# A change to a kernel

A Trainium2 kernel in Tile. Each change is traced through the code before it is run; then its result is given, and at the end why.

## The inputs

From the reference program:

~~~python
kernel_name = 'mk_conv_attn_hybrid_d4_conv_nhwc96_1f976d'
~~~

The reference program's inputs, by name, type and shape:

~~~text
x: float32 [4, 64, 64, 96]
L0_conv_in_proj_w: float32 [384, 96]
L0_conv_conv_w: float32 [192, 1, 3, 3]
L0_conv_conv_b: float32 [192]
L0_conv_x_proj_weight: float32 [4, 38, 192]
L0_conv_dt_projs_weight: float32 [4, 192, 6]
L0_conv_dt_projs_bias: float32 [4, 192]
L0_conv_A_logs: float32 [768, 16]
L0_conv_Ds: float32 [768]
L0_conv_out_norm_w: float32 [192]
L0_conv_out_norm_b: float32 [192]
L0_conv_out_proj_w: float32 [96, 192]
L1_conv_in_proj_w: float32 [768, 192]
L1_conv_conv_w: float32 [384, 1, 3, 3]
L1_conv_conv_b: float32 [384]
L1_conv_x_proj_w: float32 [4, 44, 384]
L1_conv_dt_w: float32 [4, 384, 12]
L1_conv_dt_b: float32 [4, 384]
L1_conv_A_logs: float32 [1536, 16]
L1_conv_Ds: float32 [1536]
L1_conv_out_norm_w: float32 [384]
L1_conv_out_norm_b: float32 [384]
L1_conv_out_proj_w: float32 [192, 384]
L2_attn_Wqkv: float32 [96, 288]
L2_attn_bqkv: float32 [288]
L2_attn_Wff: float32 [96, 96]
L2_attn_bff: float32 [96]
L2_ffn_W1: float32 [384, 96]
L2_ffn_b1: float32 [384]
L2_ffn_W2: float32 [96, 384]
L2_ffn_b2: float32 [96]
L3_attn_Wqkv: float32 [96, 288]
L3_attn_bqkv: float32 [288]
L3_attn_Wff: float32 [96, 96]
L3_attn_bff: float32 [96]
L3_ffn_W1: float32 [384, 96]
L3_ffn_b1: float32 [384]
L3_ffn_W2: float32 [96, 384]
L3_ffn_b2: float32 [96]
~~~

## The kernel

This version passes the check below. Parts that the changes do not touch are left out, as marked.

~~~python
from contextlib import ExitStack
import concourse.bass as bass
import concourse.tile as tile
from concourse import mybir
F32 = mybir.dt.float32
F16 = mybir.dt.float16
F8 = mybir.dt.float8e5
AF = mybir.ActivationFunctionType
ALU = mybir.AluOpType
AX = mybir.AxisListType
PSUM = bass.MemoryType.PSUM
DRAM = bass.MemoryType.DRAM
NB, HH, WW, CH = 4, 64, 64, 96
# ... lines 14 to 45 stand in the diff
        def load(name, shape):
            t = pool.tile(list(shape), F32, name=f"{cfg.pre}_{name}", tag=name)
# ... lines 48 to 112 stand in the diff
                    )
# ... lines 114 to 120 stand in the diff
                        nc.tensor.matmul(
                            pc[:, :n].rearrange("p (r w) -> p r w", w=W),
                            self.diag[:, c, t, :],
                            pad[:, r0 + dy : r0 + dy + r, dx : dx + W],
# ... lines 125 to 286 stand in the diff
                    nc.tensor.matmul(pm[:, :n], self.mean_w, yv[:, c, :], start=(c == 0), stop=(c == C - 1))
                for c in range(C):
                    nc.vector.tensor_tensor(yv[:, c, :], yv[:, c, :], pm[:, :n], ALU.subtract)
                sq = wp.tile([P, C, 512], F32, name=f"sq_{nm}", tag="sq")
                nc.scalar.activation(sq[:, :, :n], yv, AF.Square)
                pv = ps.tile([P, 512], F32, name=f"pv_{nm}", tag="pv")
                for c in range(C):
                    nc.tensor.matmul(pv[:, :n], self.mean_w, sq[:, c, :n], start=(c == 0), stop=(c == C - 1))
                rs = wp.tile([P, 512], F32, name=f"rs_{nm}", tag="rs")
                nc.scalar.activation(rs[:, :n], pv[:, :n], AF.Sqrt, bias=self.eps)
                nc.vector.reciprocal(rs[:, :n], rs[:, :n])
# ... lines 298 to 385 stand in the diff
    with ExitStack() as ctx:
        w = {k[3:]: v for k, v in ins.items() if k.startswith("l1_")}
        blk = Block(tc, ctx, cfg, w, ident, dram)
        cp = ctx.enter_context(tc.tile_pool(name="l1c", bufs=1))
        cst = {}
        for name in ("fw", "fh_re", "fh_im", "ih_re", "ih_im", "iw_re", "iw_im"):
            cst[name] = cp.tile(list(consts[name].shape), F32, name=f"c_{name}", tag=name)
            nc.sync.dma_start(out=cst[name], in_=consts[name])
        for b in range(NB):
            xin = blk.keep_tile("xin", (CH, 2, cfg.L), b)
            image = x0[b].rearrange("(h w) c -> w h c", w=WW)
            with (
                tc.tile_pool(name=f"ff{b}", bufs=1) as fp,
                tc.tile_pool(name=f"ffps{b}", bufs=2, space=PSUM) as fps,
            ):
                xw = fp.tile([WW, HH, CH], F32, name=f"xw_{b}", tag="xw")
                nc.sync.dma_start(out=xw, in_=image)
                z = fp.tile([HH, 2 * WF, CH], F32, name=f"z_{b}", tag="z")
                for c0 in range(0, CH, 6):
                    pz = fps.tile([HH, 6, 2 * WF], F32, name=f"pfz_{b}_{c0}", tag="pfz")
                    for i in range(6):
                        nc.tensor.matmul(pz[:, i, :], xw[:, :, c0 + i], cst["fw"], start=True, stop=True)
                    nc.any.tensor_copy(z[:, :, c0 : c0 + 6], pz.rearrange("p c k -> p k c"))
                for k0 in range(0, WF, 4):
                    nk = min(4, WF - k0)
                    px = fps.tile([CH, 4, 2, HH], F32, name=f"pfx_{b}_{k0}", tag="pfx")
                    for i in range(nk):
                        o = px[:, i, :, :].rearrange("p r h -> p (r h)")
                        nc.tensor.matmul(o, z[:, k0 + i, :], cst["fh_re"], start=True, stop=False)
                        nc.tensor.matmul(o, z[:, WF + k0 + i, :], cst["fh_im"], start=False, stop=True)
                    for r in range(2):
                        nc.any.tensor_copy(
# ... lines 418 to 427 stand in the diff
                    tc.tile_pool(name=f"f1ps{b}", bufs=2, space=PSUM) as ps,
# ... lines 429 to 446 stand in the diff
                                po[:, :m, :],
                            )
                        k0 += nk
                with (
                    tc.tile_pool(name=f"fi{b}", bufs=2) as ip,
                    tc.tile_pool(name=f"fips{b}", bufs=2, space=PSUM) as ips,
                ):
                    v = op.tile([WF, 2, HH, CH], F32, name=f"v_{b}", tag="v")
                    for c0 in range(0, CH, 4):
                        pv = ips.tile([WF, 4, 2, HH], F32, name=f"piv_{b}_{c0}", tag="piv")
                        for i in range(4):
                            o = pv[:, i, :, :].rearrange("p r h -> p (r h)")
                            nc.tensor.matmul(o, att[:, :, 0, c0 + i], cst["ih_re"], start=True, stop=False)
                            nc.tensor.matmul(o, att[:, :, 1, c0 + i], cst["ih_im"], start=False, stop=True)
                        for r in range(2):
                            nc.any.tensor_copy(
                                v[:, r, :, c0 : c0 + 4].rearrange("p h c -> p c h"), pv[:, :, r, :]
                            )
                    HC = 16
                    for h0 in range(0, HH, HC):
                        xr = ip.tile([WW, HC, CH], F32, name=f"xr1_{b}_{h0}", tag="xr1")
                        nc.sync.dma_start(out=xr, in_=image[:, h0 : h0 + HC, :])
                        for i0 in range(0, HC, 4):
                            po = ips.tile([WW, 4, CH], F32, name=f"pio_{b}_{h0}_{i0}", tag="pio")
# ... lines 471 to 489 left out
    nc.scalar.activation(s, s, AF.Sqrt, bias=eps, scale=1.0 / CH)
# ... lines 491 to 493 left out
def token_layers(tc, ins, consts, ident, x1, out):
    nc = tc.nc
    with ExitStack() as ctx:
        cp = ctx.enter_context(tc.tile_pool(name="tkc", bufs=1))
        eps = cp.tile([128, 1], F32, name="tk_eps", tag="eps")
# ... lines 499 to 532 left out
        wp = ctx.enter_context(tc.tile_pool(name="tkw", bufs=2))
        ps = ctx.enter_context(tc.tile_pool(name="tkps", bufs=2, space=PSUM))
        for b in range(NB):
            x = tp.tile([128, NT, CH], F32, name=f"tok_{b}", tag="tok")
            nc.sync.dma_start(out=x, in_=x1[b].rearrange("(p t) c -> p t c", t=NT))
            for ly, d in zip((2, 3), wts):
# ... lines 539 to 568 left out
                wo = wp.tile([CH + 1, CH], F32, name=f"wo_{nm}", tag="wo")
                nc.sync.dma_start(out=wo[CH : CH + 1, :], in_=d["bff"])
                nc.vector.tensor_copy(wo[:CH, :], pw)
                for g in range(NT // 4):
# ... lines 573 to 578 left out
                    po = ps.tile([128, 4, CH], F32, name=f"pao_{nm}_{g}", tag="po")
# ... lines 580 to 583 left out
                xn = layer_norm(nc, wp, x, eps, nm + "f")
                for g in range(NT // 4):
# ... lines 586 to 600 left out
                    po = ps.tile([128, 4, CH], F32, name=f"pfo_{nm}_{g}", tag="po")
# ... lines 602 to 621 left out
def build(tc, ins, consts, out):
    nc = tc.nc
    with (
        tc.tile_pool(name="const", bufs=1) as cp,
        tc.tile_pool(name="dram", bufs=1, space=DRAM) as dram,
    ):
        ident = cp.tile([128, 128], F32, name="ident", tag="ident")
        nc.sync.dma_start(out=ident, in_=consts["ident"])
        x0 = [dram.tile([LTOK, CH], F32, name=f"x0_{b}", tag=f"x0_{b}") for b in range(NB)]
# ... lines 631 to 633 left out
        token_layers(tc, ins, consts, ident, x1, out)
def _constants(np):
    n, k = np.arange(WW), np.arange(WF)
    aw = 2 * np.pi * (np.outer(n, k) % WW) / WW
    cw, sw = np.cos(aw), np.sin(aw)
    sw[:, 0] = sw[:, WF - 1] = 0.0
    ah = 2 * np.pi * (np.outer(n, n) % HH) / HH
    ch, sh = np.cos(ah), np.sin(ah)
    rw, rh = 1 / np.sqrt(WW), 1 / np.sqrt(HH)
    fold = np.where((k == 0) | (k == WF - 1), 1.0, 2.0)[:, None]
    g = np.arange(CH)
    c = {
        "ident": np.eye(128),
        "group": (g[:, None] // 3 == g[None, :] // 3) / 3.0,
        "head_mask": (g[:, None] // 16 == g[None, :] // 16) * 16**-0.5,
        "fw": np.concatenate([cw, -sw], 1) * rw,
        "fh_re": np.concatenate([ch, -sh], 1) * rh,
        "fh_im": np.concatenate([sh, ch], 1) * rh,
        "ih_re": np.concatenate([ch, sh], 1) * rh,
        "ih_im": np.concatenate([-sh, ch], 1) * rh,
        "iw_re": cw.T * fold * rw,
        "iw_im": -sw.T * fold * rw,
# ... lines 656 to 683 stand in the diff
def kernel(**inputs):
    import numpy as np
    import concourse.bacc as bacc
    from concourse.bass_utils import run_bass_kernel_spmd
    a = {k: np.asarray(v) for k, v in inputs.items()}
    data = {
        "x": a["x"].reshape(NB, LTOK, CH),
        "xT": a["x"].reshape(NB, LTOK, CH).transpose(0, 2, 1),
    }
    for cfg, pre, names in (
        (CFG0, "L0_conv_", ("x_proj_weight", "dt_projs_weight", "dt_projs_bias")),
        (CFG1, "L1_conv_", ("x_proj_w", "dt_w", "dt_b")),
    ):
        g = {k[len(pre) :]: v for k, v in a.items() if k.startswith(pre)}
        g.update({new: g[old] for new, old in zip(("x_proj", "dt_w", "dt_b"), names)})
        data.update({f"{cfg.pre}_{k}": v for k, v in _block_inputs(np, cfg, g).items()})
    for ly in (2, 3):
        at, ff = f"L{ly}_attn_", f"L{ly}_ffn_"
        data[f"l{ly}_wqkv"] = np.concatenate([a[at + "Wqkv"], a[at + "bqkv"][None]])
        data[f"l{ly}_wff"] = a[at + "Wff"]
        data[f"l{ly}_bff"] = a[at + "bff"][None]
        data[f"l{ly}_w1"] = a[ff + "W1"].T
# ... lines 706 to 709 left out
    arrays, ins, consts = {}, {}, {}
# ... lines 711 to 722 left out
~~~

## The check

Each version is built for the chip and then run in the instruction-level simulator with its race detector on. The run must end, and the outputs must be finite and agree with the reference within bounds. A version can fail by a data race, a semaphore race, a deadlock, NaN or inf, wrong values, a read of memory that it has not written, or a refusal by the build. The simulator fills memory that was never written with NaN and refuses most reads of bytes that still belong to an earlier tile. Tile gives a tile its slot at its first write; tiles of one tag take their slots in the order in which the code first writes them, while other ready work may be reordered; a deadlock over slots is found when the kernel is built.

## Change 1, to the kernel above

~~~diff
--- before.py
+++ after.py
@@ -14,32 +14,33 @@
 LTOK = HH * WW
 WF = WW // 2 + 1
 NST = 16
+C, P = 3, 128
 class Cfg:
-    def __init__(self, pre, P, C, KI, H, W, R, seg_len, sub_lens, rows, out_cols, eps):
+    def __init__(self, pre, NI, KI, H, W, R, seg_len, sub_len, rows, out_cols, eps):
         self.pre = pre
-        self.P, self.C, self.KI = P, C, KI
-        self.DI = P * C
+        self.NI, self.PI, self.KI = NI, P // NI, KI
+        self.DI = C * self.PI
         self.H, self.W, self.L = H, W, H * W
         self.R, self.M = R, R + 2 * NST
-        self.seg_len, self.sub_lens = seg_len, sub_lens
+        self.seg_len, self.sub_len = seg_len, sub_len
         self.nseg = self.L // seg_len
+        self.nsub = seg_len // sub_len
         self.rows = rows
         self.out_cols = out_cols
         self.eps = eps
-CFG0 = Cfg("l0", 96, 2, 1, HH, WW, 6, 1024, (512, 512), [8] * 8, None, 1e-5)
-CFG1 = Cfg("l1", 128, 3, 2, HH, WF, 12, 704, (384, 320), [13, 13, 13, 13, 12], (7, 7, 7, 6, 6), 1e-5)
-def columns(t, idx, cfg, wh, start, n):
-    a = t[:, idx, :]
-    if not wh:
-        return a[:, start : start + n].rearrange("p (a b) -> p a b", a=1)
-    w0, nw = start // cfg.H, n // cfg.H
-    return a.rearrange("p (h w) -> p w h", w=cfg.W)[:, w0 : w0 + nw, :]
+CFG0 = Cfg("l0", 2, 1, HH, WW, 6, 1024, 512, [8] * 8, None, 1e-5)
+CFG1 = Cfg("l1", 1, 2, HH, WF, 12, 704, 352, [13, 13, 13, 13, 12], (7, 7, 7, 6, 6), 1e-5)
+NBLK = 4
+def by_column(flat, cfg):
+    return flat.rearrange("p (h w) -> p w h", w=cfg.W)
+def by_row(flat, cfg):
+    return flat.rearrange("p (w h) -> p h w", h=cfg.H)
 def shaped(flat, like):
     return flat.rearrange("p (a b) -> p a b", a=like.shape[1])
 class Block:
     def __init__(self, tc, ctx, cfg, w, ident, dram):
         self.tc, self.nc, self.cfg, self.dram = tc, tc.nc, cfg, dram
-        nc, P, C = tc.nc, cfg.P, cfg.C
+        nc = tc.nc
         pool = ctx.enter_context(tc.tile_pool(name=cfg.pre + "w", bufs=1))
         self.keep = ctx.enter_context(tc.tile_pool(name=cfg.pre + "keep", bufs=1))
         self.ident = ident
@@ -48,65 +49,74 @@
             nc.sync.dma_start(out=t, in_=w[name])
             return t
         self.inw = load("inw", (CH, cfg.KI, 2 * cfg.DI))
-        self.xpw = load("xpw", (P, C, 2, 2 * cfg.M))
-        self.dtw = load("dtw", (cfg.R, 4, cfg.DI))
+        self.xpw = load("xpw", (P, C, 4, cfg.NI * cfg.M))
+        self.dtw = load("dtw", (cfg.NI * cfg.R, 4, C * P))
         self.dtb = load("dtb", (P, C, 4))
         self.conv_b = load("conv_b", (P, C))
         self.lnw = load("lnw", (P, C))
         self.lnb = load("lnb", (P, C))
         self.wo = load("wo", (P, C, w["wo"].shape[2]))
+        self.mean_w = load("mean_w", (P, P))
         convw = load("conv_w", (P, C, 9))
         alog = load("alog", (P, C, 4, NST))
         ds = load("ds", (P, C, 4))
         self.A = pool.tile([P, C, 4, NST], F32, name=cfg.pre + "_A", tag="A")
         nc.scalar.activation(self.A, alog, AF.Exp)
         nc.vector.tensor_scalar(self.A, self.A, -1.0, None, ALU.mult)
-        self.dsum = pool.tile([P, C], F32, name=cfg.pre + "_dsum", tag="dsum")
-        nc.vector.tensor_reduce(self.dsum, ds, AX.X, ALU.add)
+        dsum = pool.tile([P, C], F32, name=cfg.pre + "_dsum", tag="dsum")
+        nc.vector.tensor_reduce(dsum, ds, AX.X, ALU.add)
+        self.skip = pool.tile([P, C, P], F32, name=cfg.pre + "_skip", tag="skip")
         self.diag = pool.tile([P, C, 9, P], F32, name=cfg.pre + "_diag", tag="diag")
         for c in range(C):
+            nc.vector.tensor_scalar(self.skip[:, c, :], ident, dsum[:, c : c + 1], None, ALU.mult)
             for t in range(9):
                 nc.vector.tensor_scalar(
-                    self.diag[:, c, t, :], ident[:P, :P], convw[:, c, t : t + 1], None, ALU.mult
+                    self.diag[:, c, t, :], ident, convw[:, c, t : t + 1], None, ALU.mult
                 )
-        self.mean_w = pool.tile([P, P], F32, name=cfg.pre + "_meanw", tag="meanw")
-        nc.vector.memset(self.mean_w, 1.0 / cfg.DI)
         self.eps = pool.tile([P, 1], F32, name=cfg.pre + "_eps", tag="eps")
         nc.vector.memset(self.eps, cfg.eps)
-    def keep_tile(self, name, shape, b):
-        return self.keep.tile(list(shape), F32, name=f"{self.cfg.pre}_{name}_{b}", tag=name)
-    def project(self, b, xin):
+    def keep_tile(self, name, shape, g):
+        return self.keep.tile(list(shape), F32, name=f"{self.cfg.pre}_{name}_{g}", tag=name)
+    def dram_tile(self, name, shape, g):
+        pre = self.cfg.pre
+        return self.dram.tile(list(shape), F32, name=f"{pre}_{name}_{g}", tag=f"{pre}{name}")
+    def in_proj(self, out, half, c, xin, views):
+        nc, cfg = self.nc, self.cfg
+        col = half * cfg.DI + c * cfg.PI
+        for i in range(cfg.NI):
+            for ki in range(cfg.KI):
+                rhs = views(xin[i][:, ki, :])
+                o = out[i * cfg.PI : (i + 1) * cfg.PI, :]
+                nc.tensor.matmul(
+                    o if len(rhs.shape) == 2 else shaped(o, rhs),
+                    self.inw[:, ki, col : col + cfg.PI],
+                    rhs,
+                    start=(ki == 0),
+                    stop=(ki == cfg.KI - 1),
+                )
+    def project(self, g, xin):
         nc, tc, cfg = self.nc, self.tc, self.cfg
-        P, C, H, W = cfg.P, cfg.C, cfg.H, cfg.W
-        u = self.keep_tile("u", (P, C, cfg.L), b)
-        nmax = max(cfg.rows) * W
-        xd = [
-            self.dram.tile([2 * cfg.M, cfg.L], F32, name=f"{cfg.pre}_xd_{b}_{j}", tag=f"{cfg.pre}xd{j}")
-            for j in range(2)
-        ]
+        H, W, L, M, NI = cfg.H, cfg.W, cfg.L, cfg.M, cfg.NI
+        us = [self.dram_tile(f"u{j}", (P, C, L), g) for j in range(2)]
+        xd = [self.dram_tile(f"xd{k}", (NI, M, L), g) for k in range(4)]
         with (
-            tc.tile_pool(name=f"{cfg.pre}pad{b}", bufs=2) as padp,
-            tc.tile_pool(name=f"{cfg.pre}pj{b}", bufs=3) as stp,
-            tc.tile_pool(name=f"{cfg.pre}pjps{b}", bufs=2, space=PSUM) as ps,
+            tc.tile_pool(name=f"{cfg.pre}pad{g}", bufs=2) as padp,
+            tc.tile_pool(name=f"{cfg.pre}pju{g}", bufs=1) as up,
+            tc.tile_pool(name=f"{cfg.pre}pj{g}", bufs=2) as stp,
+            tc.tile_pool(name=f"{cfg.pre}pjps{g}", bufs=2, space=PSUM) as ps,
         ):
+            u = up.tile([P, C, L], F32, name=f"{cfg.pre}_uu_{g}", tag="uu")
             for c in range(C):
-                pad = padp.tile([P, H + 2, W + 2], F32, name=f"pad_{b}_{c}", tag="pad")
+                pad = padp.tile([P, H + 2, W + 2], F32, name=f"pad_{g}_{c}", tag="pad")
                 nc.gpsimd.memset(pad[:, 0, :], 0.0)
                 nc.gpsimd.memset(pad[:, H + 1, :], 0.0)
                 nc.gpsimd.memset(pad[:, 1 : H + 1, 0:1], 0.0)
                 nc.gpsimd.memset(pad[:, 1 : H + 1, W + 1 : W + 2], 0.0)
                 r0 = 0
                 for r in cfg.rows:
-                    pi = ps.tile([P, 512], F32, name=f"pi_{b}_{c}_{r0}", tag="pi")
+                    pi = ps.tile([P, 512], F32, name=f"pi_{g}_{c}_{r0}", tag="pi")
                     n = r * W
-                    for ki in range(cfg.KI):
-                        nc.tensor.matmul(
-                            pi[:, :n],
-                            self.inw[:, ki, c * P : (c + 1) * P],
-                            xin[:, ki, r0 * W : r0 * W + n],
-                            start=(ki == 0),
-                            stop=(ki == cfg.KI - 1),
-                        )
+                    self.in_proj(pi[:, :n], 0, c, xin, lambda t: t[:, r0 * W : r0 * W + n])
                     nc.vector.tensor_copy(
                         pad[:, 1 + r0 : 1 + r0 + r, 1 : 1 + W],
                         pi[:, :n].rearrange("p (r w) -> p r w", w=W),
@@ -114,7 +124,7 @@
                     r0 += r
                 r0 = 0
                 for r in cfg.rows:
-                    pc = ps.tile([P, 512], F32, name=f"pc_{b}_{c}_{r0}", tag="pc")
+                    pc = ps.tile([P, 512], F32, name=f"pc_{g}_{c}_{r0}", tag="pc")
                     n = r * W
                     for t in range(9):
                         dy, dx = divmod(t, 3)
@@ -125,162 +135,193 @@
                             start=(t == 0),
                             stop=(t == 8),
                         )
-                    last = nc.scalar.activation(
+                    nc.scalar.activation(
                         u[:, c, r0 * W : r0 * W + n], pc[:, :n], AF.Silu, bias=self.conv_b[:, c : c + 1]
                     )
                     r0 += r
-            with tc.issue_after(last.ins):
-                nc.scalar.preload_act_table_set("natural_log_exp_and_others")
+                nc.sync.dma_start(out=us[0][:, c, :], in_=u[:, c, :])
+            per = 2 if 2 * NI * M <= P else 1
+            n, S = cfg.sub_len, cfg.seg_len
             for j in range(2):
                 for s in range(cfg.nseg):
-                    stage = stp.tile([2 * cfg.M, cfg.seg_len], F32, name=f"xds_{b}_{j}_{s}", tag="xds")
-                    off = 0
-                    for n in cfg.sub_lens:
-                        px = ps.tile([2 * cfg.M, 512], F32, name=f"px_{b}_{j}_{s}_{off}", tag="px")
+                    seg = slice(s * S, (s + 1) * S)
+                    v = u[:, :, seg]
+                    if j == 1:
+                        v = stp.tile([P, C, S], F32, name=f"{cfg.pre}_ut_{g}_{s}", tag="ut")
                         for c in range(C):
-                            rhs = columns(u, c, cfg, j == 1, s * cfg.seg_len + off, n)
-                            nc.tensor.matmul(
-                                shaped(px[:, :n], rhs),
-                                self.xpw[:, c, j, :],
-                                rhs,
-                                start=(c == 0),
-                                stop=(c == C - 1),
+                            nc.gpsimd.tensor_copy(
+                                v[:, c, :].rearrange("p (w h) -> p w h", h=H),
+                                by_column(u[:, c, :], cfg)[:, s * S // H : (s + 1) * S // H, :],
                             )
-                        nc.vector.tensor_copy(stage[:, off : off + n], px[:, :n])
-                        off += n
-                    nc.sync.dma_start(
-                        out=xd[j][:, s * cfg.seg_len : (s + 1) * cfg.seg_len], in_=stage
-                    )
-        return u, xd
-    def scan(self, b, u, xd):
+                        nc.sync.dma_start(out=us[1][:, :, seg], in_=v)
+                    for k0 in range(0, 2, per):
+                        dirs = [j + 2 * (k0 + i) for i in range(per)]
+                        stage = stp.tile([per * NI * M, S], F32, name=f"xds_{g}_{j}_{k0}_{s}", tag="xds")
+                        for i in range(cfg.nsub):
+                            px = ps.tile([per * NI * M, 512], F32, name=f"px_{g}_{j}_{k0}_{s}_{i}", tag="px")
+                            for c in range(C):
+                                nc.tensor.matmul(
+                                    px[:, :n],
+                                    self.xpw[:, c, 2 * j + k0 : 2 * j + k0 + per, :].rearrange("p k m -> p (k m)"),
+                                    v[:, c, i * n : (i + 1) * n],
+                                    start=(c == 0),
+                                    stop=(c == C - 1),
+                                )
+                            nc.vector.tensor_copy(stage[:, i * n : (i + 1) * n], px[:, :n])
+                        for q, k in enumerate(dirs):
+                            nc.sync.dma_start(
+                                out=xd[k][:, :, seg].rearrange("i m l -> (i m) l"),
+                                in_=stage[q * NI * M : (q + 1) * NI * M, :],
+                            )
+        return us, xd
+    def scan(self, g, us, xd):
         nc, tc, cfg = self.nc, self.tc, self.cfg
-        P, C, S, R, M = cfg.P, cfg.C, cfg.seg_len, cfg.R, cfg.M
-        NG = 2
-        y = self.keep_tile("y", (P, C, cfg.L), b)
+        S, R, M, NI, PI = cfg.seg_len, cfg.R, cfg.M, cfg.NI, cfg.PI
+        n_sub, sub = cfg.nsub, cfg.sub_len
+        ys = [self.dram_tile(f"y{j}", (P, C, cfg.L), g) for j in range(2)]
         with (
-            tc.tile_pool(name=f"{cfg.pre}sd{b}", bufs=2) as dp,
-            tc.tile_pool(name=f"{cfg.pre}st{b}", bufs=1) as stp,
-            tc.tile_pool(name=f"{cfg.pre}sw{b}", bufs=4) as wp,
-            tc.tile_pool(name=f"{cfg.pre}sps{b}", bufs=1, space=PSUM) as ps,
+            tc.tile_pool(name=f"{cfg.pre}sd{g}", bufs=4) as dp,
+            tc.tile_pool(name=f"{cfg.pre}sb{g}", bufs=3) as bp,
+            tc.tile_pool(name=f"{cfg.pre}sy{g}", bufs=5) as yp,
+            tc.tile_pool(name=f"{cfg.pre}st{g}", bufs=2) as stp,
+            tc.tile_pool(name=f"{cfg.pre}sw{g}", bufs=3) as wp,
+            tc.tile_pool(name=f"{cfg.pre}sps{g}", bufs=2, space=PSUM) as ps,
         ):
             items = []
             for k in (0, 2, 1, 3):
                 order = range(cfg.nseg - 1, -1, -1) if k >= 2 else range(cfg.nseg)
                 items += [(k, s, i == 0, i == cfg.nseg - 1) for i, s in enumerate(order)]
-            def prepare(k, s):
-                wh, row, c0 = k % 2 == 1, (k // 2) * M, s * S
-                nm = f"{b}_{k}_{s}"
-                dts = dp.tile([R, S], F32, name=f"dts_{nm}", tag="dts")
-                nc.sync.dma_start(out=dts, in_=xd[k % 2][row : row + R, c0 : c0 + S])
-                got = []
-                for c in range(C):
-                    pd = ps.tile([P, 2, 512], F32, name=f"pd_{nm}_{c}", tag="pd", bufs=(8 - 2 * C) // 2)
-                    d = dp.tile([P, S], F32, name=f"delta_{nm}_{c}", tag=f"delta{c}")
-                    x = dp.tile([P, S], F32, name=f"du_{nm}_{c}", tag=f"du{c}")
-                    e = dp.tile([P, S], F32, name=f"e_{nm}_{c}", tag="e", bufs=1)
-                    bias = self.dtb[:, c, k : k + 1]
-                    off = 0
-                    for i, n in enumerate(cfg.sub_lens):
-                        p = pd[:, i, :n]
-                        nc.tensor.matmul(
-                            p,
-                            self.dtw[:, k, c * P : (c + 1) * P],
-                            dts[:, off : off + n],
-                            start=True,
-                            stop=True,
+            def subs(t):
+                return t.rearrange("p (b l) -> p b l", b=n_sub) if len(t.shape) == 2 else t[:, :, :sub]
+            def prepare(k, s, c):
+                c0 = s * S
+                nm = f"{g}_{k}_{s}_{c}"
+                if c == 0:
+                    self.dts = dp.tile([NI * R, S], F32, name=f"dts_{nm}", tag="dts", bufs=2)
+                    for i in range(NI):
+                        nc.sync.dma_start(
+                            out=self.dts[i * R : (i + 1) * R, :], in_=xd[k][i, 0:R, c0 : c0 + S]
                         )
-                        nc.scalar.activation(e[:, off : off + n], p, AF.Abs, bias=bias)
-                        nc.scalar.activation(d[:, off : off + n], p, AF.Relu, bias=bias)
-                        off += n
-                    nc.scalar.activation(e, e, AF.Exp, scale=-1.0)
-                    nc.vector.tensor_scalar(x, e, 1.0, 1.0, ALU.add, ALU.subtract)
-                    nc.gpsimd.tensor_tensor(x, e, x, ALU.subtract)
-                    nc.scalar.activation(e, e, AF.Ln, bias=1.0)
-                    nc.gpsimd.tensor_tensor(e, e, x, ALU.add)
-                    nc.gpsimd.tensor_tensor(d, d, e, ALU.add)
-                    uu = columns(u, c, cfg, wh, c0, S)
-                    nc.gpsimd.tensor_tensor(shaped(x, uu), shaped(d, uu), uu, ALU.mult)
-                    got.append((d, x))
-                return got
-            ready = prepare(*items[0][:2])
+                uu = dp.tile([P, S], F32, name=f"us_{nm}", tag="us", bufs=2)
+                nc.sync.dma_start(out=uu, in_=us[k % 2][:, c, c0 : c0 + S])
+                y = yp.tile([P, S], F32, name=f"y_{nm}", tag="y")
+                pd = ps.tile([P, n_sub, 512], F32, name=f"pd_{nm}", tag="pd", bufs=1)
+                for i in range(n_sub):
+                    nc.tensor.matmul(
+                        pd[:, i, :sub],
+                        self.dtw[:, k, c * P : (c + 1) * P],
+                        self.dts[:, i * sub : (i + 1) * sub],
+                        start=True,
+                        stop=True,
+                    )
+                d = dp.tile([P, S], F32, name=f"delta_{nm}", tag="delta")
+                nc.scalar.activation(subs(d), subs(pd), AF.Exp, bias=self.dtb[:, c, k : k + 1])
+                nc.scalar.activation(d, d, AF.Ln, bias=1.0)
+                x = dp.tile([P, S], F32, name=f"du_{nm}", tag="du")
+                nc.vector.tensor_tensor(x, d, uu, ALU.mult)
+                return d, x, uu, y
+            def broadcast(k, s, n, what):
+                t = bp.tile([P, 2, S], F32, name=f"bc{what}_{g}_{k}_{s}_{n}", tag=f"bc{what}")
+                r0 = R + what * NST + n
+                for i in range(NI):
+                    nc.sync.dma_start(
+                        out=t[i * PI : (i + 1) * PI],
+                        in_=xd[k][i : i + 1, r0 : r0 + 2, s * S : (s + 1) * S].to_broadcast([PI, 2, S]),
+                    )
+                return t
+            def finish(job):
+                h, cc, acc, first, stop, y, store = job
+                o = wp.tile([P, S], F32, name=f"hc_{store[0]}", tag="hc")
+                nc.vector.tensor_tensor(o, h, cc, ALU.mult)
+                for i in range(n_sub):
+                    nc.tensor.matmul(
+                        acc[:, i, :sub], self.ident, o[:, i * sub : (i + 1) * sub], start=first, stop=stop
+                    )
+                if stop:
+                    nc.scalar.copy(subs(y), subs(acc))
+                    if store[1] is not None:
+                        nc.sync.dma_start(out=store[1], in_=y)
+            ready = {c: prepare(*items[0][:2], c) for c in range(C)}
+            state, job = None, None
             for it, (k, s, first, last) in enumerate(items):
-                wh, rev, row, c0 = k % 2 == 1, k >= 2, (k // 2) * M, s * S
+                rev = k >= 2
                 step = -1 if rev else 1
-                nm = f"{b}_{k}_{s}"
+                now, ready = ready, {}
                 if first:
                     state = [
-                        stp.tile([P, NST], F32, name=f"state_{b}_{k}_{c}", tag=f"state{c}") for c in range(C)
+                        stp.tile([P, NST], F32, name=f"state_{g}_{k}_{c}", tag=f"state{c}") for c in range(C)
                     ]
-                now = ready
-                acc = [ps.tile([P, 2, 512], F32, name=f"acc_{nm}_{c}", tag=f"acc{c}") for c in range(C)]
-                for n in range(NST):
-                    if n == NST // 2 and it + 1 < len(items):
-                        ready = prepare(*items[it + 1][:2])
-                    if n % NG == 0:
-                        bc = []
-                        for what in range(2):
-                            t = dp.tile([P, NG, S], F32, name=f"bc{what}_{nm}_{n}", tag=f"bc{what}")
-                            r0 = row + R + what * NST + n
-                            nc.sync.dma_start(
-                                out=t,
-                                in_=xd[k % 2][r0 : r0 + NG, c0 : c0 + S]
-                                .rearrange("(o n) l -> o n l", o=1)
-                                .to_broadcast([P, NG, S]),
+                for n0 in range(0, NST, NBLK):
+                    end = n0 + NBLK == NST
+                    bcs = [[broadcast(k, s, n, w) for w in range(2)] for n in range(n0, n0 + NBLK, 2)]
+                    if k >= 2 and n0 == NBLK:
+                        before = [yp.tile([P, S], F32, name=f"yv_{g}_{k}_{s}_{c}", tag="yv", bufs=4) for c in range(C)]
+                        for c in range(C):
+                            nc.sync.dma_start(out=before[c], in_=ys[k % 2][:, c, s * S : (s + 1) * S])
+                    for c in range(C):
+                        delta, du, uu, y = now[c]
+                        acc = ps.tile([P, n_sub, 512], F32, name=f"acc_{g}_{k}_{s}_{n0}_{c}", tag="acc", bufs=1)
+                        adds = [(self.ident, y)] if n0 > 0 else []
+                        if n0 == 0 and k == 0:
+                            adds.append((self.skip[:, c, :], uu))
+                        if end and k >= 2:
+                            adds.append((self.ident, before[c]))
+                        for n in range(n0, n0 + NBLK):
+                            nm = f"{g}_{k}_{s}_{n}_{c}"
+                            b, cc = (t[:, n % 2, :] for t in bcs[(n - n0) // 2])
+                            a = ps.tile([P, S], F32, name=f"a_{nm}", tag="a")
+                            h = wp.tile([P, S], F32, name=f"h_{nm}", tag="h")
+                            st = state[c][:, n : n + 1]
+                            nc.scalar.activation(a, delta, AF.Exp, scale=self.A[:, c, k, n : n + 1])
+                            nc.gpsimd.tensor_tensor(h, du, b, ALU.mult)
+                            nc.vector.tensor_tensor_scan(
+                                h[:, ::step],
+                                a[:, ::step],
+                                h[:, ::step],
+                                0.0 if first else st,
+                                ALU.mult,
+                                ALU.add,
                             )
-                            bc.append(t)
-                    for c in range(C):
-                        delta, du = now[c]
-                        da = wp.tile([P, S], F32, name=f"da_{nm}_{n}_{c}", tag="da")
-                        h = wp.tile([P, S], F32, name=f"h_{nm}_{n}_{c}", tag="h")
-                        st = state[c][:, n : n + 1]
-                        nc.scalar.activation(da, delta, AF.Exp, scale=self.A[:, c, k, n : n + 1])
-                        nc.gpsimd.tensor_tensor(h, du, bc[0][:, n % NG, :], ALU.mult)
-                        nc.vector.tensor_tensor_scan(
-                            h[:, ::step],
-                            da[:, ::step],
-                            h[:, ::step],
-                            0.0 if first else st,
-                            ALU.mult,
-                            ALU.add,
-                        )
-                        if not last:
-                            nc.scalar.copy(st, h[:, 0:1] if rev else h[:, S - 1 : S])
-                        nc.vector.tensor_tensor(da, h, bc[1][:, n % NG, :], ALU.mult)
-                        off = 0
-                        for i, m in enumerate(cfg.sub_lens):
-                            nc.tensor.matmul(
-                                acc[c][:, i, :m],
-                                self.ident[:P, :P],
-                                da[:, off : off + m],
-                                start=(n == 0),
-                                stop=(n == NST - 1),
-                            )
-                            off += m
-                for c in range(C):
-                    off = 0
-                    for i, m in enumerate(cfg.sub_lens):
-                        yy = columns(y, c, cfg, wh, c0 + off, m)
-                        a = shaped(acc[c][:, i, :m], yy)
-                        if k == 0:
-                            uu = columns(u, c, cfg, wh, c0 + off, m)
-                            nc.vector.scalar_tensor_tensor(
-                                yy, uu, self.dsum[:, c : c + 1], a, ALU.mult, ALU.add
-                            )
-                        else:
-                            nc.vector.tensor_tensor(yy, yy, a, ALU.add)
-                        off += m
+                            if not last:
+                                nc.scalar.copy(st, h[:, 0:1] if rev else h[:, S - 1 : S])
+                            if job:
+                                finish(job)
+                            if n == n0:
+                                for j, (lhs, rhs) in enumerate(adds):
+                                    for i in range(n_sub):
+                                        nc.tensor.matmul(
+                                            acc[:, i, :sub], lhs, rhs[:, i * sub : (i + 1) * sub],
+                                            start=(j == 0), stop=False,
+                                        )
+                            stop = n == n0 + NBLK - 1
+                            to = ys[k % 2][:, c, s * S : (s + 1) * S] if end and stop else None
+                            job = (h, cc, acc, n == n0 and not adds, stop, y, (nm, to))
+                        if end and it + 1 < len(items):
+                            ready[c] = prepare(*items[it + 1][:2], c)
+            finish(job)
+        return ys
+    def merge(self, g, ys, pool):
+        nc, tc, cfg = self.nc, self.tc, self.cfg
+        y = pool.tile([P, C, cfg.L], F32, name=f"{cfg.pre}_y_{g}", tag="y")
+        with tc.tile_pool(name=f"{cfg.pre}mg{g}", bufs=2) as mp:
+            for c in range(C):
+                t = mp.tile([P, cfg.L], F32, name=f"{cfg.pre}_yc_{g}_{c}", tag="yc")
+                nc.sync.dma_start(out=y[:, c, :], in_=ys[0][:, c, :])
+                nc.sync.dma_start(out=t, in_=ys[1][:, c, :])
+                v = y[:, c, :].rearrange("p (h w) -> p h w", w=cfg.W)
+                eng = nc.gpsimd if c == C - 1 else nc.vector
+                eng.tensor_tensor(v, v, by_row(t, cfg), ALU.add)
         return y
-    def normalize(self, b, y):
+    def normalize(self, g, y):
         nc, tc, cfg = self.nc, self.tc, self.cfg
-        P, C = cfg.P, cfg.C
         with (
-            tc.tile_pool(name=f"{cfg.pre}ln{b}", bufs=2) as wp,
-            tc.tile_pool(name=f"{cfg.pre}lnps{b}", bufs=2, space=PSUM) as ps,
+            tc.tile_pool(name=f"{cfg.pre}ln{g}", bufs=2) as wp,
+            tc.tile_pool(name=f"{cfg.pre}lnps{g}", bufs=2, space=PSUM) as ps,
         ):
             start = 0
             for r in cfg.rows:
                 n = r * cfg.W
-                nm = f"{cfg.pre}_{b}_{start}"
+                nm = f"{cfg.pre}_{g}_{start}"
                 yv = y[:, :, start : start + n]
                 pm = ps.tile([P, 512], F32, name=f"pm_{nm}", tag="pm")
                 for c in range(C):
@@ -298,88 +339,100 @@
                 for c in range(C):
                     nc.gpsimd.tensor_tensor(yv[:, c, :], yv[:, c, :], rs[:, :n], ALU.mult)
                 start += n
-    def gate(self, wp, ps, b, xin, y, start, n, wh):
+    def gate(self, wp, ps, g, xin, y, start, n, wh):
         nc, cfg = self.nc, self.cfg
-        P, C = cfg.P, cfg.C
-        nm = f"{cfg.pre}_{b}_{start}"
+        nm = f"{cfg.pre}_{g}_{start}"
+        def view(t):
+            if not wh:
+                return t[:, start : start + n]
+            w0, nw = start // cfg.H, n // cfg.H
+            return by_column(t, cfg)[:, w0 : w0 + nw, :]
         t = wp.tile([P, C, 512], F32, name=f"gt_{nm}", tag="gt")
-        g = wp.tile([P, C, 512], F32, name=f"gz_{nm}", tag="gz")
+        gz = wp.tile([P, C, 512], F32, name=f"gz_{nm}", tag="gz")
         for c in range(C):
             pz = ps.tile([P, 512], F32, name=f"pz_{nm}_{c}", tag="pz")
-            for ki in range(cfg.KI):
-                rhs = columns(xin, ki, cfg, wh, start, n)
-                nc.tensor.matmul(
-                    shaped(pz[:, :n], rhs),
-                    self.inw[:, ki, cfg.DI + c * P : cfg.DI + (c + 1) * P],
-                    rhs,
-                    start=(ki == 0),
-                    stop=(ki == cfg.KI - 1),
-                )
-            nc.scalar.activation(g[:, c, :n], pz[:, :n], AF.Silu)
-            yv = columns(y, c, cfg, wh, start, n)
-            nc.vector.tensor_scalar(
-                shaped(t[:, c, :n], yv), yv, self.lnw[:, c : c + 1], self.lnb[:, c : c + 1], ALU.mult, ALU.add
-            )
-            nc.gpsimd.tensor_tensor(t[:, c, :n], t[:, c, :n], g[:, c, :n], ALU.mult)
+            self.in_proj(pz[:, :n], 1, c, xin, view)
+            nc.scalar.activation(gz[:, c, :n], pz[:, :n], AF.Silu)
+            yv = view(y[:, c, :])
+            o = t[:, c, :n] if len(yv.shape) == 2 else shaped(t[:, c, :n], yv)
+            nc.vector.tensor_scalar(o, yv, self.lnw[:, c : c + 1], self.lnb[:, c : c + 1], ALU.mult, ALU.add)
+            nc.gpsimd.tensor_tensor(t[:, c, :n], t[:, c, :n], gz[:, c, :n], ALU.mult)
         return t
 def layer0(tc, ins, consts, ident, dram, x0):
     nc = tc.nc
     cfg = CFG0
+    PI = cfg.PI
     with ExitStack() as ctx:
         w = {k[3:]: v for k, v in ins.items() if k.startswith("l0_")}
         blk = Block(tc, ctx, cfg, w, ident, dram)
         cp = ctx.enter_context(tc.tile_pool(name="l0c", bufs=1))
         grp = cp.tile([CH, CH], F32, name="grp", tag="grp")
         nc.sync.dma_start(out=grp, in_=consts["group"])
-        for b in range(NB):
-            xn = blk.keep_tile("xin", (CH, 1, LTOK), b)
-            nc.sync.dma_start(out=xn[:, 0, :], in_=ins["xT"][b])
+        for g in range(NB // cfg.NI):
+            stats = []
+            for i in range(cfg.NI):
+                gm = cp.tile([CH, 1], F32, name=f"gm_{g}_{i}", tag=f"gm{g}{i}")
+                rs = cp.tile([CH, 1], F32, name=f"grs_{g}_{i}", tag=f"grs{g}{i}")
+                stats.append((gm, rs))
+            def load(pool, i, first):
+                b = g * cfg.NI + i
+                xn = pool.tile([CH, 1, LTOK], F32, name=f"l0_xin_{b}_{first}", tag=f"xin{i}")
+                nc.sync.dma_start(out=xn[:, 0, :], in_=ins["xT"][b])
+                gm, rs = stats[i]
+                if first:
+                    with (
+                        tc.tile_pool(name=f"gn{b}", bufs=1) as gp,
+                        tc.tile_pool(name=f"gnps{b}", bufs=1, space=PSUM) as gps,
+                    ):
+                        st = gp.tile([CH, 8, 6], F32, name=f"gst_{b}", tag="gst")
+                        for q in range(8):
+                            nc.vector.bn_stats(st[:, q, :], xn[:, 0, q * 512 : (q + 1) * 512])
+                        mv = gp.tile([CH, 2], F32, name=f"gmv_{b}", tag="gmv")
+                        nc.vector.bn_aggr(mv, st.rearrange("p a b -> p (a b)"))
+                        pg = gps.tile([CH, 1], F32, name=f"pg_{b}", tag="pg")
+                        nc.tensor.matmul(pg, grp, mv[:, 0:1], start=True, stop=True)
+                        nc.vector.tensor_copy(gm, pg)
+                        dv = gp.tile([CH, 1], F32, name=f"gdv_{b}", tag="gdv")
+                        nc.vector.tensor_tensor(dv, mv[:, 0:1], gm, ALU.subtract)
+                        nc.vector.scalar_tensor_tensor(dv, dv, dv, mv[:, 1:2], ALU.mult, ALU.add)
+                        pv = gps.tile([CH, 1], F32, name=f"pgv_{b}", tag="pgv")
+                        nc.tensor.matmul(pv, grp, dv, start=True, stop=True)
+                        nc.scalar.activation(rs, pv, AF.Sqrt, bias=blk.eps[:CH])
+                        nc.vector.reciprocal(rs, rs)
+                nc.vector.tensor_scalar(xn[:, 0, :], xn[:, 0, :], gm, rs, ALU.subtract, ALU.mult)
+                return xn
+            with tc.tile_pool(name=f"l0x{g}", bufs=1) as xp:
+                us, xd = blk.project(g, [load(xp, i, True) for i in range(cfg.NI)])
+            ys = blk.scan(g, us, xd)
             with (
-                tc.tile_pool(name=f"gn{b}", bufs=1) as gp,
-                tc.tile_pool(name=f"gnps{b}", bufs=1, space=PSUM) as gps,
+                tc.tile_pool(name=f"l0y{g}", bufs=1) as yp,
+                tc.tile_pool(name=f"l0z{g}", bufs=1) as xp,
+                tc.tile_pool(name=f"f0{g}", bufs=2) as wp,
+                tc.tile_pool(name=f"f0ps{g}", bufs=2, space=PSUM) as ps,
             ):
-                st = gp.tile([CH, 8, 6], F32, name=f"gst_{b}", tag="gst")
-                for i in range(8):
-                    nc.vector.bn_stats(st[:, i, :], xn[:, 0, i * 512 : (i + 1) * 512])
-                mv = gp.tile([CH, 2], F32, name=f"gmv_{b}", tag="gmv")
-                nc.vector.bn_aggr(mv, st.rearrange("p a b -> p (a b)"))
-                pg = gps.tile([CH, 1], F32, name=f"pg_{b}", tag="pg")
-                nc.tensor.matmul(pg, grp, mv[:, 0:1], start=True, stop=True)
-                gm = gp.tile([CH, 1], F32, name=f"gm_{b}", tag="gm")
-                nc.vector.tensor_copy(gm, pg)
-                dv = gp.tile([CH, 1], F32, name=f"gdv_{b}", tag="gdv")
-                nc.vector.tensor_tensor(dv, mv[:, 0:1], gm, ALU.subtract)
-                nc.vector.scalar_tensor_tensor(dv, dv, dv, mv[:, 1:2], ALU.mult, ALU.add)
-                pv = gps.tile([CH, 1], F32, name=f"pgv_{b}", tag="pgv")
-                nc.tensor.matmul(pv, grp, dv, start=True, stop=True)
-                rs = gp.tile([CH, 1], F32, name=f"grs_{b}", tag="grs")
-                nc.scalar.activation(rs, pv, AF.Sqrt, bias=blk.eps)
-                nc.vector.reciprocal(rs, rs)
-                nc.vector.tensor_scalar(xn[:, 0, :], xn[:, 0, :], gm, rs, ALU.subtract, ALU.mult)
-            u, xd = blk.project(b, xn)
-            y = blk.scan(b, u, xd)
-            blk.normalize(b, y)
-            with (
-                tc.tile_pool(name=f"f0{b}", bufs=2) as wp,
-                tc.tile_pool(name=f"f0ps{b}", bufs=2, space=PSUM) as ps,
-            ):
-                for i in range(LTOK // 512):
-                    xr = wp.tile([128, 4, CH], F32, name=f"xr_{b}_{i}", tag="xr")
-                    tok = slice(i * 512, (i + 1) * 512)
-                    nc.sync.dma_start(out=xr, in_=ins["x"][b, tok, :].rearrange("(t p) c -> p t c", p=128))
-                    t = blk.gate(wp, ps, b, xn, y, i * 512, 512, False)
-                    po = ps.tile([128, 4, CH], F32, name=f"po_{b}_{i}", tag="po")
-                    for q in range(4):
-                        for c in range(cfg.C):
-                            nc.tensor.matmul(
-                                po[:, q, :],
-                                t[:, c, q * 128 : (q + 1) * 128],
-                                blk.wo[:, c, :],
-                                start=(c == 0),
-                                stop=(c == cfg.C - 1),
-                            )
-                    nc.vector.tensor_tensor(xr, xr, po, ALU.add)
-                    nc.sync.dma_start(out=x0[b][tok, :].rearrange("(t p) c -> p t c", p=128), in_=xr)
+                y = blk.merge(g, ys, yp)
+                blk.normalize(g, y)
+                xin = [load(xp, i, False) for i in range(cfg.NI)]
+                for q in range(LTOK // 512):
+                    tok = slice(q * 512, (q + 1) * 512)
+                    t = blk.gate(wp, ps, g, xin, y, q * 512, 512, False)
+                    for i in range(cfg.NI):
+                        b = g * cfg.NI + i
+                        half = slice(i * PI, (i + 1) * PI)
+                        xr = wp.tile([128, 4, CH], F32, name=f"xr_{b}_{q}", tag="xr")
+                        nc.sync.dma_start(out=xr, in_=ins["x"][b, tok, :].rearrange("(t p) c -> p t c", p=128))
+                        po = ps.tile([128, 4, CH], F32, name=f"po_{b}_{q}", tag="po")
+                        for m in range(4):
+                            for c in range(C):
+                                nc.tensor.matmul(
+                                    po[:, m, :],
+                                    t[half, c, m * 128 : (m + 1) * 128],
+                                    blk.wo[half, c, :],
+                                    start=(c == 0),
+                                    stop=(c == C - 1),
+                                )
+                        nc.vector.tensor_tensor(xr, xr, po, ALU.add)
+                        nc.sync.dma_start(out=x0[b][tok, :].rearrange("(t p) c -> p t c", p=128), in_=xr)
 def layer1(tc, ins, consts, ident, dram, x0, x1):
     nc = tc.nc
     cfg = CFG1
@@ -418,10 +471,14 @@
                             xin[:, r, :].rearrange("p (h w) -> p w h", w=WF)[:, k0 : k0 + nk, :],
                             px[:, :nk, r, :],
                         )
-            u, xd = blk.project(b, xin)
-            y = blk.scan(b, u, xd)
-            blk.normalize(b, y)
-            with tc.tile_pool(name=f"fo{b}", bufs=1) as op:
+            us, xd = blk.project(b, [xin])
+            ys = blk.scan(b, us, xd)
+            with (
+                tc.tile_pool(name=f"l1y{b}", bufs=1) as yp,
+                tc.tile_pool(name=f"fo{b}", bufs=1) as op,
+            ):
+                y = blk.merge(b, ys, yp)
+                blk.normalize(b, y)
                 att = op.tile([HH, WF, 2, CH], F32, name=f"att_{b}", tag="att")
                 with (
                     tc.tile_pool(name=f"f1{b}", bufs=2) as wp,
@@ -429,18 +486,18 @@
                 ):
                     k0 = 0
                     for nk in cfg.out_cols:
-                        t = blk.gate(wp, ps, b, xin, y, k0 * HH, nk * HH, True)
+                        t = blk.gate(wp, ps, b, [xin], y, k0 * HH, nk * HH, True)
                         for i0 in range(0, nk, 2):
                             m = min(2, nk - i0)
                             po = ps.tile([HH, 2, 2 * CH], F32, name=f"po1_{b}_{k0}_{i0}", tag="po")
                             for i in range(m):
-                                for c in range(cfg.C):
+                                for c in range(C):
                                     nc.tensor.matmul(
                                         po[:, i, :],
                                         t[:, c, (i0 + i) * HH : (i0 + i + 1) * HH],
                                         blk.wo[:, c, :],
                                         start=(c == 0),
-                                        stop=(c == cfg.C - 1),
+                                        stop=(c == C - 1),
                                     )
                             nc.any.tensor_copy(
                                 att[:, k0 + i0 : k0 + i0 + m, :, :].rearrange("p k r c -> p k (r c)"),
@@ -656,28 +713,37 @@
     }
     return {k: np.ascontiguousarray(v, np.float32) for k, v in c.items()}
 def _block_inputs(np, cfg, g):
-    P, C = cfg.P, cfg.C
+    NI, PI, M, R = cfg.NI, cfg.PI, cfg.M, cfg.R
     def chan(v):
-        return v.reshape(C, P).T
+        v = v.reshape((C, PI) + v.shape[1:])
+        v = v.transpose((1, 0) + tuple(range(2, v.ndim)))
+        return np.concatenate([v] * NI)
     def dirs(v):
-        v = v.reshape((4, C, P) + v.shape[1:])
-        return v.transpose((2, 1, 0) + tuple(range(3, v.ndim)))
+        v = v.reshape((4, cfg.DI) + v.shape[1:])
+        return chan(v.transpose((1, 0) + tuple(range(2, v.ndim))))
     inw = g["in_proj_w"].reshape(2 * cfg.DI, CH, cfg.KI).transpose(1, 2, 0)
-    xp = g["x_proj"]
-    xp = np.stack([np.concatenate([xp[0], xp[2]]), np.concatenate([xp[1], xp[3]])])
+    xp = np.zeros((P, C, 4, NI, M), np.float32)
+    dt = np.zeros((NI, R, 4, C, P), np.float32)
+    mean = np.zeros((P, P), np.float32)
+    for i in range(NI):
+        half = slice(i * PI, (i + 1) * PI)
+        xp[half, :, :, i] = g["x_proj"].reshape(4, M, C, PI).transpose(3, 2, 0, 1)
+        dt[i, :, :, :, half] = g["dt_w"].reshape(4, C, PI, R).transpose(3, 0, 1, 2)
+        mean[half, half] = 1.0 / cfg.DI
     wo = g["out_proj_w"]
     if cfg.KI == 2:
         wo = wo.reshape(CH, 2, cfg.DI).transpose(1, 0, 2).reshape(2 * CH, cfg.DI)
     return {
         "inw": inw,
-        "xpw": xp.reshape(2, 2 * cfg.M, C, P).transpose(3, 2, 0, 1),
-        "dtw": g["dt_w"].transpose(2, 0, 1),
+        "xpw": xp[:, :, [0, 2, 1, 3]].reshape(P, C, 4, NI * M),
+        "dtw": dt.reshape(NI * R, 4, C * P),
         "dtb": dirs(g["dt_b"].reshape(-1)),
-        "conv_w": g["conv_w"].reshape(C, P, 9).transpose(1, 0, 2),
+        "conv_w": chan(g["conv_w"].reshape(cfg.DI, 9)),
         "conv_b": chan(g["conv_b"]),
         "lnw": chan(g["out_norm_w"]),
         "lnb": chan(g["out_norm_b"]),
-        "wo": wo.T.reshape(C, P, -1).transpose(1, 0, 2),
+        "wo": chan(wo.T),
+        "mean_w": mean,
         "alog": dirs(g["A_logs"]),
         "ds": dirs(g["Ds"]),
     }
~~~

### Trace

1. Hunks in order.
 - Configuration: `P=128`, `C=3` for both layers. Layer 0 gets `NI=2`, `PI=64`, `DI=192`, M=38. Layer 1 gets `NI=1`, `PI=128`, `DI=384`, M=44. Sub-lengths are 512 and 352.
 - `Block`: new weight shapes, loaded `mean_w`, new `skip`, column helpers, `in_proj`.
 - `project`: u in pool `pju`, copies to DRAM `us`, four `xd` tensors, `ut` and `xds` stages, the table preload removed.
 - `scan`: new pools, tags `dts us delta du bc0 bc1 y yv state h hc`, PSUM tags `pd acc a`, deferred `finish`.
 - `merge`, `normalize`, `gate`; `layer0` by pairs of images; `layer1` call sites; `_block_inputs` packing.

2. Packing of weights. `chan` sends channel c*PI+p to partition p of chunk c and repeats it NI times. `in_proj` takes columns `half*DI + c*PI`, PI wide, the same map. `xp[half, :, :, i]` is (PI, C, 4, M), and the right side, transposed (3,2,0,1), has that shape. `dt[i, :, :, :, half]` is (R, 4, C, PI), matched by transpose (3,0,1,2). The order `[0, 2, 1, 3]` puts direction j+2(k0+q) at index 2j+k0+q: j=1, k0=0 gives indices 2 and 3, directions 1 and 3, which is `dirs`. `mean_w` holds 1/DI on diagonal blocks of PI, so each image is averaged over its own 192 channels. The packing agrees with its readers.

3. Operand legality of `in_proj`. For i=1 the output is `out[64:128, :]`, 64 columns of weight, K=96. The start partition 64 is a permitted column position. Could the second image's `start=True` destroy the first's sum? The Trainium skill's PSUM page says a first matmul clears the bank only in the quadrants it writes; partitions 0-63 and 64-127 are different quadrants. Closed. In layer 1 the two `ki` matmuls run as one group.

4. `project`, layer 0: 2*2*38=152 exceeds 128, so `per=1` and px has 76 rows; layer 1: 88 rows, `per=2`. Tags pi, pc, px times two are six banks. For j=1, s=3 the copy reads columns 48 to 64 of `by_column`, sixteen times 64 = 1024 elements, which fills `v[:, c, :]`; in layer 1 s=2 gives columns 22 to 33, 704 elements. All of `us[1]` and each `xd` segment is written before `scan` reads it. GpSimd touches only SBUF here.

5. PSUM in `scan`: pd takes two banks, acc two, and `a` [128, 1024] fp32 two banks times two slots: eight in all. Layer 1's `a` of 2816 bytes pads to two banks, also eight. ScalarE writes `a` in fp32; the scan has `a` from PSUM and `h` from SBUF, one PSUM tensor input. GpSimd's product uses SBUF only. `pd[:, i, :sub]` and `acc[:, i, :sub]` start on their own banks, so groups for i=0 and 1 do not share bits.

6. Accumulation, by hand. k=0, n0=0, c=0: `adds` holds the skip pair; at n=0 it writes both banks with start, and `first` is false for n=0's job. The job for n=3 has stop and copies acc to y at c=1's n=0, before c=1's acc is first written. At n0=4, c=0 `adds` reads y, already copied. At n0=12 the job's `to` is set and y goes to DRAM. k=2, n0=0: `adds` is empty, `first` is true at n=0, so finish starts the group. k=2, n0=12: y and then `before[c]`, loaded at n0=4, are added. k=1 has neither skip nor before. The last job is closed by `finish(job)` after the loop.

7. Is there a slot cycle on `us`, with `bufs=2` but three chunks? Opening: the load for c=2 needs c=0's tile, whose last reader for k=0 is the skip matmul at n0=0, c=0, later in the code. That matmul needs acc, `skip` and c=0's `uu`, none of which needs c=2's load. Other ready work may pass, so the skip runs and the slot frees. For item 1, c=2's load waits for that item's c=0 skip, which waits for the previous item's last finish, again independent of the c=2 load. No cycle.

8. Other tags. `delta` and `du` have four slots: three current plus one; `prepare(next, 1)` needs old c=0, whose four blocks are already issued. `y` has five slots and is first written only in the next item's first block. `bc` with three slots: a new block's second tile needs the old first tile, whose last finish is issued at n0+2 of c=2. `h` and `hc` with three hold current and deferred. `yv` has four with three per item; the next item's loads come after the old adds. `state` is written at each non-last segment and read at the next, the first using 0.0. All close.

9. Space, layer 0 scan per partition: dts 8, us 8, delta 16, du 16, bc 48, y 20, yv 16, h and hc 24 KiB, 156 in total; weights come to about 30 KiB, mainly diag 13.5 and dtw 6. About 187 of the 208 KiB the Trainium skill's SBUF page calls usable. Project needs about 146 plus 30. Layer 1 tiles are shorter.

10. Numerics. The compensated softplus becomes Exp then Ln of 1+e. The loss is about one fp32 rounding near one, so it matters only for very small delta. Overflow would need a pre-activation above 88. The dt values are not printed; ordinary ones are safe. The removed preload only chose a table; the Trainium skill says loads are placed before activations that need them.

11. Output side. `merge` adds `by_row(t)` of shape [P, H, W] to y viewed in the same shape, both DMAs filling the tiles first. In `layer0`, `t[half]` and `blk.wo[half]` share start partition 0 or 64, K=64. Do two row tiles write one bank concurrently? Each i has its own `po` tile of 1536 bytes with two slots, and slot reuse follows the vector read. `gm` and `rs` have tags of their own and outlive the stats pools; the second `load` reuses them. `blk.eps[:CH]` matches 96 partitions.

12. The DRAM tiles `us`, `xd`, `ys` are new tiles for each g. `ys[j]` is written by k=j, read at n0=4 of k=j+2, then rewritten after the add consumed it; these are tile accesses with tracked order.

13. Forecast: nothing found fails. The riskiest new access is the `us` slot held for the skip matmul, closed by the skip needing nothing that depends on the c=2 load. Residual risk lies in the simplified softplus and in the empty layer 0 keep pool. A pass is expected.

Verdict before the run: it passes the check (chance of passing: 80 in 100).

### Result

The version passed the check.

## Why change 1 passed

A near version produced NaN or inf:

~~~text
NonfiniteError: l0_y0_0_829 has 131072 nan elements, 100%
~~~

From that version to this one (the hunks that bear on the fault; one other is left out):

~~~diff
--- before.py
+++ after.py
@@ -206,6 +206,4 @@
                 nc.sync.dma_start(out=uu, in_=us[k % 2][:, c, c0 : c0 + S])
                 y = yp.tile([P, S], F32, name=f"y_{nm}", tag="y")
-                if k >= 2:
-                    nc.sync.dma_start(out=y, in_=ys[k % 2][:, c, c0 : c0 + S])
                 pd = ps.tile([P, n_sub, 512], F32, name=f"pd_{nm}", tag="pd", bufs=1)
                 for i in range(n_sub):
@@ -257,8 +255,16 @@
                     end = n0 + NBLK == NST
                     bcs = [[broadcast(k, s, n, w) for w in range(2)] for n in range(n0, n0 + NBLK, 2)]
+                    if k >= 2 and n0 == NBLK:
+                        before = [yp.tile([P, S], F32, name=f"yv_{g}_{k}_{s}_{c}", tag="yv", bufs=4) for c in range(C)]
+                        for c in range(C):
+                            nc.sync.dma_start(out=before[c], in_=ys[k % 2][:, c, s * S : (s + 1) * S])
                     for c in range(C):
                         delta, du, uu, y = now[c]
                         acc = ps.tile([P, n_sub, 512], F32, name=f"acc_{g}_{k}_{s}_{n0}_{c}", tag="acc", bufs=1)
-                        opened = n0 > 0 or k != 1
+                        adds = [(self.ident, y)] if n0 > 0 else []
+                        if n0 == 0 and k == 0:
+                            adds.append((self.skip[:, c, :], uu))
+                        if end and k >= 2:
+                            adds.append((self.ident, before[c]))
                         for n in range(n0, n0 + NBLK):
                             nm = f"{g}_{k}_{s}_{n}_{c}"
~~~

The easiest place to break is the turn from k=0 to k=2. Item order makes k=2 start at the segment that k=0 has just finished (s=3 in layer 0), while its store is deferred. `prepare(*items[it + 1][:2], c)` runs right after chunk c's n=15, but that job's copy and store wait for `finish(job)` in the next chunk, or for c=2 in the next item.

The near version loaded `ys` into `y` inside `prepare`, so in code order the load came before the first store of those bytes. Tracked dependencies then order the store after the load; they cannot make the load wait. The message fits: 128 × 1024 = 131072 elements, 100% NaN, in `l0_y0_0`. The exact pair is not named; likely it is k=2, s=3, c=0. Layer 1 and the turn to k=3 have the same shape; not run.

Here `if k >= 2 and n0 == NBLK` puts the load after block n0=0, whose first `finish(job)` closes the previous item's last store. The value is added only at n0=12 from `before[c]`, and the new store of chunk c is issued after that add, by the deferred `finish(job)`. The deciding rule, code order of store and load, comes from the code together with the message's NaN.

On a chip. No chip run of this version is shown, and a pass in the simulator leaves that open.

The trace in hindsight. The forecast was right. Steps 6 and 12 decided it: `before[c]` is "loaded at n0=4", and the deferred job is followed through `finish`. They stop short of the turn: step 12 closes on "tracked order", which the near version had too; what counts is that the previous item's last finish precedes the load. Step 13 ranked the `us` slot as riskiest and passed over this load. One clause of step 8 is inexact: `y` is not always "first written only in the next item's first block", since the tile of c=2 is first written by the deferred `finish(job)` at n0=4, c=0; the five slots still suffice. The pass settles, for the simulator, the slot doubts of steps 7 and 8, the space estimate of step 9, and the simplified softplus of step 10, which rested on dt values not printed.

To carry over. When a store is deferred by one job and the next item's loads are issued early, check in code order, at the item where direction turns, that the store of those DRAM bytes comes before the load; dependency tracking cannot supply a later write to an earlier read.
